# A change to a kernel

A Trainium2 kernel in Tile. Each change is traced through the code before it is run; then its result is given, and at the end why.

## The kernel

This version passes the check below. Parts that the changes do not touch are left out, as marked.

~~~python
from contextlib import ExitStack
import concourse.bass as bass
import concourse.tile as tile
from concourse import mybir
from concourse.bass import ds
from concourse.masks import make_identity
from concourse._compat import with_exitstack
F32 = mybir.dt.float32
F32R = mybir.dt.float32r
BF16 = mybir.dt.bfloat16
F8 = mybir.dt.float8e4
I32 = mybir.dt.int32
I16 = mybir.dt.int16
AF = mybir.ActivationFunctionType
OP = mybir.AluOpType
AX = mybir.AxisListType
PSUM = bass.MemoryType.PSUM
DRAM = bass.MemoryType.DRAM
DVE = mybir.EngineType.DVE
POOL = mybir.EngineType.Pool
PE = mybir.EngineType.PE
ACT = mybir.EngineType.Activation
SLOPE = 0.2
EPS = 1e-5
# ... lines 25 to 37 stand in the diff
    tc: tile.TileContext,
    x, src, dst,
    W1, a_src1, a_dst1, b1, g1, be1, Wr1, br1,
    W2, a_src2, a_dst2, b2, g2, be2, Wr2, br2,
    out,
):
    pool = ctx.enter_context(tc.tile_pool(name="flag", bufs=1))
    flag = pool.tile([1, 1], I32, name="flag")
    in_order(tc, x, src, dst, W1, a_src1, a_dst1, b1, g1, be1, Wr1, br1,
             W2, a_src2, a_dst2, b2, g2, be2, Wr2, br2, out, flag)
# ... lines 48 to 59 left out
):
    nc = tc.nc
    N, D = x.shape
    E = src.shape[0]
    H, C1 = a_src1.shape
    HC = H * C1
    C2 = W2.shape[1]
    P = 128
    NB = -(-N // P)
    LAST = N - (NB - 1) * P
    Q = 125
    F = E // Q
    NK1, NK2 = D // 128, HC // 128
# ... lines 73 to 83 stand in the diff
        return min(GB * P, N - gi * GB * P)
    def tiles_of(b):
        return J if b < NB - 1 else JL
    const = ctx.enter_context(tc.tile_pool(name="const", bufs=1))
    dram = ctx.enter_context(tc.tile_pool(name="dram", bufs=1, space=DRAM))
    table1 = dram.tile([N, HC], F32, name="table1")
    table2 = dram.tile([N, C2], F32, name="table2")
    h0T_d = dram.tile([NG, 128, NK1, GB * P], F32, name="h0T_d")
# ... lines 92 to 104 stand in the diff
    ident_b = const.tile([128, 128], BF16, name="ident_b")
    nc.vector.tensor_copy(ident_b, ident)
    ones_r = const.tile([2, P], F32R, name="ones_r")
    nc.vector.tensor_scalar(ones_r, ident[0:2, :P], 0.0, 1.0, op0=OP.mult, op1=OP.add)
    eps = const.tile([128, 1], F32, name="eps")
    nc.vector.memset(eps, EPS)
    iota_i = const.tile([128, 128], I32, name="iota_i")
    nc.gpsimd.iota(iota_i, pattern=[[1, 128]], base=0, channel_multiplier=0)
    iota_f = const.tile([128, 128], F32, name="iota_f")
    nc.vector.tensor_copy(iota_f, iota_i)
    node_i = const.tile([128, 1], I32, name="node_i")
# ... lines 116 to 122 stand in the diff
    at_last = const.tile([128, NB], I32, name="at_last")
    quarter_i = const.tile([128, 1], I32, name="quarter_i")
    nc.vector.tensor_scalar(quarter_i, node_i, 5, None, op0=OP.logical_shift_right)
    quarter_f = const.tile([128, 1], F32, name="quarter_f")
    nc.vector.tensor_copy(quarter_f, quarter_i)
    mine = const.tile([128, 4], BF16, name="mine")
    nc.vector.tensor_scalar(mine, iota_f[:, :4], quarter_f, None, op0=OP.is_equal)
    asad1 = const.tile([P, NB, 2 * H], F32, name="asad1")
    asad2 = const.tile([P, NB, 2], F32, name="asad2")
    for t in (asad1, asad2):
        nc.gpsimd.memset(t[:, NB - 1, :], 0.0)
    mark = const.tile([128, 1], F32, name="mark")
    flag_f = const.tile([1, 1], F32, name="flag_f")
    def bcast(vec, n, parts=P):
        return bass.AP(tensor=vec.tensor, offset=vec.offset, ap=[[0, parts], [1, n]])
# ... lines 138 to 151 left out
    def split_biases(pool):
# ... lines 153 to 160 left out
        nc.vector.tensor_sub(lo, v, hi.bitcast(F32))
        for i, t in enumerate((hi, lo)):
            nc.sync.dma_start(parts_d[i, :].rearrange("(p c) -> p c", p=128), t.bitcast(F32))
    def bias_rows(pool, name):
# ... lines 165 to 172 stand in the diff
        ti = pool.tile(shape, I32, name=name + "i")
        nc.vector.tensor_copy(ti, t)
        q = pool.tile(shape, F32, name=name + "q")
        nc.vector.tensor_copy(q, ti)
        nc.vector.scalar_tensor_tensor(t, q, -float(by), v, op0=OP.mult, op1=OP.add)
        up = pool.tile(shape, F32, name=name + "u")
        nc.vector.tensor_scalar(up, t, float(by), None, op0=OP.is_ge)
        nc.vector.tensor_add(q, q, up)
        nc.vector.tensor_scalar(up, t, 0.0, None, op0=OP.is_lt)
        nc.vector.tensor_sub(q, q, up)
        nc.vector.scalar_tensor_tensor(t, q, -float(by), v, op0=OP.mult, op1=OP.add)
        return q, t
    def edge_list(ep, pe):
        d_i = ep.tile([Q, F + 1], I32, name="d_i")
        nc.sync.dma_start(d_i[:, :F], dst.rearrange("(p f) -> p f", f=F))
        nc.sync.dma_start(d_i[:Q - 1, F:], dst.rearrange("(p f) -> p f", f=F)[1:, 0:1])
        end = ep.tile([1, 1], I32, name="end")
        nc.vector.memset(end, -1)
# ... lines 191 to 291 stand in the diff
                yield
            for t, to in ((k16, rel_s), (s16, idx_s)):
                tf = ep.tile([NB, S], F32, tag="tf", name="tf")
                nc.vector.tensor_copy(tf, t)
                yield
                pt = pe.tile([128, 512], F32, name="pe")
                for j in range(J):
                    nc.tensor.transpose(pt[:, j * NB:(j + 1) * NB], tf[:, j * 128:(j + 1) * 128], ident[:NB, :NB])
                for _ in range(3):
                    yield
                nc.vector.tensor_copy(to.rearrange("p (b j) -> p j b", j=J),
                                      pt[:, :J * NB].rearrange("p (j b) -> p j b", b=NB))
            hi_i = ep.tile([128, NB * J], I32, name="hi_i")
            nc.vector.tensor_scalar(hi_i, idx_s, P.bit_length() - 1, None, op0=OP.logical_shift_right)
            for o, e, j in CLASSES:
# ... lines 307 to 353 stand in the diff
        nc.vector.scalar_tensor_tensor(p, iota_f[:, :NB], float(J), p, op0=OP.mult, op1=OP.add)
        nc.vector.tensor_copy(at_last, p)
    def folded(tmp, heads, cols, a_s, a_d, q):
        t = tmp.tile([128, 4, heads * cols], F32, name="ab")
        for i, a in enumerate((a_s, a_d)):
            q.dma_start(t[:, i, :], bcast(a, heads * cols, 128))
        return [t[:, i, :] for i in range(4)]
    def fold(abs_, w, nk, heads, cols, to):
        for h in range(heads):
            cs = slice(h * cols, (h + 1) * cols)
            for k in range(nk):
                for m in range(2):
                    nc.vector.scalar_tensor_tensor(abs_[2 + m][:, cs], w[:, k, cs], 1.0, abs_[m][:, cs],
                                                   op0=OP.mult, op1=OP.mult,
                                                   accum_out=to[:, k, m * heads + h:m * heads + h + 1])
# ... lines 369 to 371 left out
        P = z.shape[0]
# ... lines 373 to 377 left out
        for _ in range(apart):
# ... lines 379 to 381 left out
        for _ in range(apart // 2 + 1):
# ... lines 383 to 386 left out
    def parts_of(pool, v, n, name):
        part = pool.tile([P, 3, n], BF16, name=name, bufs=1)
# ... lines 389 to 394 left out
    def window(pool, b):
        t = pool.tile([128, WIN], I16, name="near", bufs=3)
        for q in range(4):
            o = b * S + 512 * q
            nc.sync.dma_start(t[32 * q:32 * q + 32], rel16_d[o:o + WIN][None, :].to_broadcast([32, WIN]))
        return t
    def one_hot(pool, list_, n, name, bufs=3):
        oh = pool.tile([128, n], BF16, name=name, bufs=bufs)
        nc.vector.tensor_scalar(oh, list_, node_f, None, op0=OP.is_equal)
        return oh
    def by_quarter(t, v, n, heads):
        for i in range(3):
            nc.vector.tensor_tensor(t[:, :, :, i, :], v(i)[:, :, None, :].to_broadcast([P, n, 4, 2 * heads]),
# ... lines 408 to 420 stand in the diff
        for j0 in range(0, J, G):
            n = min(G, J - j0)
            pq = pp.tile([128, 512], F32, name="pq", bufs=nq)
            q = pq[:, :n * heads * NB].rearrange("p (j h b) -> p j h b", h=heads, b=NB)
            for j in range(n):
                o = POS.index(j0 + j) * 128
# ... lines 427 to 435 left out
    def weights(heads, own, al, alo_d, sr, rows, pp, nq, fill, steps):
        R, G = heads * NB, group_of(heads)
# ... lines 438 to 444 left out
        keep = sr.tile([R, S + 2], BF16, name="keep")
# ... lines 446 to 449 left out
        def to_rows(t, n_fill):
            for j0 in range(0, J, 4):
                n = min(4, J - j0)
                pq = pp.tile([128, 512], F32, name="pq", bufs=nq)
# ... lines 454 to 459 left out
        def to_slots(t, then, n_fill):
            for j0 in range(0, J, G):
                n = min(G, J - j0)
                pq = pp.tile([128, 512], F32, name="pq", bufs=nq)
# ... lines 464 to 478 left out
        nc.vector.scalar_tensor_tensor(fl(al), fl(al), SLOPE, fl(al), op0=OP.mult, op1=OP.max)
# ... lines 480 to 496 left out
        nc.vector.tensor_mul(al, al, s)
        nc.vector.tensor_scalar(eo, eo, 2.0, None, op0=OP.mult)
        alo = own.rearrange("p j v b -> p (j v b)")[:, :NB * J * (heads + 1)].rearrange(
            "p (b j c) -> p b j c", j=J, c=heads + 1)
        for o, e, j in CLASSES:
            nc.vector.tensor_tensor(alo.rearrange("p b j c -> p j c b")[:, j::4, :heads, :], eo[:, o:e], s[:, o:e], OP.mult)
        nc.scalar.activation(alo[:, :, :, heads], rel_s.rearrange("p (b j) -> p b j", j=J), AF.Copy)
# ... lines 504 to 510 stand in the diff
        def filled(n):
            for _ in range(n):
                next(fill, None)
        a_s, a_d = own[:, :, 0, :], own[:, :, 1, :]
        C = WIN // 128
        R = 4 * NB
        pen = sr.tile([R, WIN + 1], BF16, name="pen")
        for q in range(4):
            nc.sync.dma_start(pen[q * NB:(q + 1) * NB], bass.AP(
# ... lines 520 to 526 left out
        for c0 in range(0, C, 4):
            n = min(4, C - c0)
            pq = pp.tile([128, 512], F32, name="pq", bufs=3)
# ... lines 530 to 532 left out
            nc.scalar.activation(xs[:, c0 * 128:(c0 + n) * 128], pq[:R, :n * 128], AF.Copy)
# ... lines 534 to 536 left out
        nc.vector.tensor_add(al, al, a_d)
        leaky(al)
        nc.vector.tensor_tensor_scan(fw, pen[:, 0:WIN], xs, -BIG, op0=OP.add, op1=OP.max)
        nc.vector.tensor_tensor_scan(bw[:, ::-1], pen[:, 1:WIN + 1][:, ::-1], xs[:, ::-1], -BIG, op0=OP.add, op1=OP.max)
        nc.vector.tensor_max(fw, fw, bw)
# ... lines 542 to 555 stand in the diff
        nc.scalar.activation(share, al, AF.Exp)
        nc.vector.tensor_sub(eo, eo, m)
        nc.scalar.activation(eo, eo, AF.Exp)
        nc.vector.tensor_scalar(ends[:, :, :, 1], al, -1.0, None, op0=OP.is_ge)
        nc.vector.scalar_tensor_tensor(ends[:, :, :, 2], eo, 2.0, ends[:, :, :, 1], op0=OP.mult, op1=OP.mult)
    def sums(heads, cols, table, al, alo_d, ahead, lag, gp, pp, end, more, pace):
# ... lines 562 to 575 left out
        def finish(b, own, pa, ao):
# ... lines 577 to 580 left out
            if heads == 1:
                at = pa[:r, 1, f:f + 3]
# ... lines 583 to 613 left out
        with tc.manual_schedule(engines={PE, ACT, DVE}):
            for b in range(NB):
                own = gp.tile([128, width], F32, name="own", bufs=3)
# ... lines 617 to 659 left out
    with tc.tile_pool(name="m1", bufs=1) as mp:
        al1 = mp.tile([128, J, H, NB], F32, name="al1")
# ... lines 662 to 673 left out
        with tc.tile_pool(name="h0", bufs=1) as hp, tc.tile_pool(name="pm1", bufs=1, space=PSUM) as pm1, \
                ExitStack() as right, tc.manual_schedule(engines={PE}):
            w1 = mp.tile([128, NK1, W1C], F32, tag="W", name="w1")
# ... lines 677 to 680 left out
            own = so.tile([128, J, 2 * H, NB], F32, name="own")
            tabs = so.tile([P, 3, H, NB], BF16, name="tabs")
            cnt = so.tile([128, NB], F32, name="cnt")
            with tc.tile_pool(name="w1", bufs=1) as wp, tc.tile_pool(name="d1", bufs=2) as dp, \
                    tc.tile_pool(name="pd1", bufs=1, space=PSUM) as pp, \
# ... lines 686 to 707 left out
                def flip(b):
                    gi, o = b // GB, (b % GB) * P
                    if o == 0:
                        h0[gi] = (hp if gi < EARLY else wp).tile([128, NK1, cols_of(gi)], F32, name=f"h0_{gi}")
                    r = rows_of(b)
                    xt = ring[:r, b % AHEAD]
                    for k0 in range(0, NK1, 3):
                        pt = pp.tile([128, 4, 128], F32, name="pt", bufs=3)
                        for k in range(3):
                            nc.tensor.transpose(pt[:, k, :r], xt[:, (k0 + k) * 128:(k0 + k + 1) * 128],
                                                ident[:r, :r])
                        nc.scalar.activation(h0[gi][:, k0:k0 + 3, o:o + r], pt[:, :3, :r], AF.Relu)
                    if b + AHEAD < NB:
                        fetch(b + AHEAD)
                    if gi >= EARLY and (b % GB == GB - 1 or b == NB - 1):
                        nc.sync.dma_start(h0T_d[gi][:, :, :o + r], h0[gi])
# ... lines 724 to 753 left out
                def fold_w2():
                    with tc.tile_pool(name="wf", bufs=2, side="right", reuse_waits="tile") as fp:
# ... lines 756 to 774 left out
                def own_lookups():
                    with tc.tile_pool(name="sd1", bufs=1, side="right", reuse_waits="tile") as sb:
# ... lines 777 to 808 left out
                def beside():
                    with tc.tile_pool(name="fa", bufs=1, side="right", reuse_waits="tile") as ap:
# ... lines 811 to 813 left out
                    with tc.tile_pool(name="el", bufs=1, side="right", reuse_waits="tile") as ep:
# ... lines 815 to 871 left out
            scr = mp.tile([128, 2 * S], F32, tag="W", name="scr")
            with tc.tile_pool(name="pq1", bufs=1, space=PSUM) as pp:
                with tc.tile_pool(name="sb1", bufs=1) as sb:
                    n = J * H * NB
                    pick = scr[:, :n].rearrange("p (j h b) -> p j h b", h=H, b=NB)
                    for b in range(NB):
                        for _ in range(4 + b % 2):
                            next(fill, None)
                        t = sb.tile([128, S], I16, name="s", bufs=2)
                        nc.sync.dma_start(t, slo16_d[b * S:(b + 1) * S][None, :].to_broadcast([128, S]))
                        ohs = one_hot(sb, t, S, "ohs")
                        nc.gpsimd.dma_start(hot_d[b, :, :S], ohs)
                        ohh = sb.tile([128, J, NB], BF16, name="ohh", bufs=3)
# ... lines 885 to 896 stand in the diff
                with tc.tile_pool(name="sr1", bufs=1) as sr:
                    weights(H, own, al1, alo1_d, sr, scr, pp, 4, fill, (16, 14, 18, 22))
                for _ in fill:
                    pass
        with tc.tile_pool(name="w2", bufs=1, reuse_waits="tile") as wp, tc.tile_pool(name="e1", bufs=2, reuse_waits="tile") as ep, \
                tc.tile_pool(name="g1", bufs=1, reuse_waits="tile") as gp, tc.tile_pool(name="pg1", bufs=1, space=PSUM) as pp:
            w2 = mp.tile([128, NK2, R2], F32, tag="W", name="w2")
# ... lines 904 to 931 left out
            def later():
                for gi in range(EARLY, NG):
                    yield from residual(gi)
            nc.vector.tensor_copy(w2[:, :, C2:], wa2)
            def end1(b, z, _):
# ... lines 937 to 945 left out
                def flip(k0):
                    pt = pp.tile([128, 512], F32, name="p2", bufs=2).rearrange("p (k n) -> p k n", n=128)
                    for k in range(4):
                        nc.tensor.transpose(pt[:, k, :r], z[:, (k0 + k) * 128:(k0 + k + 1) * 128], ident[:r, :r])
                    return pt
                def turn(k0, pt):
                    for k in range(4):
# ... lines 953 to 964 stand in the diff
                halves = [(0, 384), (384, R2 - 384)]
                pms = [pp.tile([128, 512], F32, name="p2", bufs=2)[:r] for _ in range(2)]
                for k in range(NK2):
                    for pm, (o, n) in zip(pms, halves):
# ... lines 969 to 971 left out
                        yield
                for pm, (o, n) in zip(pms, halves):
                    nc.scalar.activation(row[:, o:o + 384], pm[:, :384], AF.Copy)
# ... lines 975 to 981 stand in the diff
        ends2 = mp.tile([128, J, NB, 3], F32, name="ends2")
        nc.vector.memset(ends2[:, :, :, 0:1], 1.0)
        ball_r = bias_rows(mp, "ball_r")
# ... lines 985 to 1011 left out
        def ahead_of(first, end, apart):
            load(first)
            load(first + 1)
            for b in range(first, end):
                load(b + 2)
                yield from residual(b, apart)
        wr2 = mp.tile([128, NK2, C2], F32, name="wr2")
        with tc.tile_pool(name="ps2", bufs=1, space=PSUM, reuse_waits="tile") as pp:
            fill = ahead_of(0, FIRST, 5)
# ... lines 1021 to 1029 stand in the diff
                    tabd = sb.tile([P, NB, 4, 3, 2], BF16, name="tabd", bufs=1)
                    v = lambda i: part[:, i, :].rearrange("p (b v) -> p b v", v=2)
                    by_quarter(tabd, v, NB, 1)
# ... lines 1033 to 1043 stand in the diff
                        if b == 5:
# ... lines 1045 to 1051 stand in the diff
                for _ in fill:
                    pass
        more = ahead_of(FIRST, NB, 3)
        each = (NB - FIRST) * (NK2 + 3) / ((NB - 1.5) * len(ROUNDS))
        with tc.tile_pool(name="w3", bufs=1, reuse_waits="tile") as wp, tc.tile_pool(name="e2", bufs=2, reuse_waits="tile") as ep, \
                tc.tile_pool(name="g2", bufs=1, reuse_waits="tile") as gp, tc.tile_pool(name="pg2", bufs=1, space=PSUM, reuse_waits="tile") as pp:
# ... lines 1058 to 1079 left out
):
    nc = tc.nc
    N, D = x.shape
    E = src.shape[0]
    H, C1 = a_src1.shape
    HC = H * C1
    C2 = W2.shape[1]
    P = 125
    NB = N // P
    NT = E // P
    TB = 5
# ... lines 1091 to 1095 left out
    NI = NB * KB
    assert NI % P == 0
    NIK = NI // P
    const = ctx.enter_context(tc.tile_pool(name="const", bufs=1))
    state = ctx.enter_context(tc.tile_pool(name="state", bufs=1))
    dram = ctx.enter_context(tc.tile_pool(name="dram", bufs=1, space=DRAM))
    table1 = dram.tile([N, R1], F32, name="table1")
# ... lines 1103 to 1106 left out
    ident = const.tile([128, 128], F32, name="ident")
# ... lines 1108 to 1110 left out
    iota_i = const.tile([P, P], I32, name="iota_i")
    nc.gpsimd.iota(iota_i, pattern=[[1, P]], base=0, channel_multiplier=0)
    iota_f = const.tile([P, P], F32, name="iota_f")
# ... lines 1114 to 1125 left out
        return bass.AP(tensor=vec.tensor, offset=vec.offset, ap=[[0, parts], [1, n]])
    def rows(t, b):
        return t[b * P:(b + 1) * P, :]
    def edges_prologue():
        with tc.tile_pool(name="ep", bufs=1) as ep, tc.tile_pool(name="epp", bufs=1, space=PSUM) as epp:
# ... lines 1131 to 1136 left out
                pt = epp.tile([P, NT], F32, name="pt" + name)
# ... lines 1138 to 1149 left out
            node_i = ep.tile([NB, 1], I32, name="node_i")
# ... lines 1151 to 1178 left out
            tri = ep.tile([NB, 2, NB], F32, name="tri")
# ... lines 1180 to 1203 left out
            first = ep.tile([P, 1, NB], F32, name="first")
# ... lines 1205 to 1278 left out
    def attend(heads, cols, R, table):
# ... lines 1280 to 1286 left out
        with tc.tile_pool(name="gp", bufs=1) as gp, tc.tile_pool(name="lw", bufs=2) as lw, \
                tc.tile_pool(name="lp", bufs=1, space=PSUM) as lp:
# ... lines 1289 to 1343 left out
                pq = lp.tile([P, TB, 2 * heads], F32, name="pq")
# ... lines 1345 to 1381 left out
    with tc.tile_pool(name="w1", bufs=1) as wp, tc.tile_pool(name="d1", bufs=2) as dp:
# ... lines 1383 to 1483 left out
~~~

## The check

Each version is built for the chip and then run in the instruction-level simulator with its race detector on. The run must end, and the outputs must be finite and agree with the reference within bounds. A version can fail by a data race, a semaphore race, a deadlock, NaN or inf, wrong values, a read of memory that it has not written, or a refusal by the build. The simulator fills memory that was never written with NaN and refuses most reads of bytes that still belong to an earlier tile. Tile gives a tile its slot at its first write; tiles of one tag take their slots in the order in which the code first writes them, while other ready work may be reordered; a deadlock over slots is found when the kernel is built. The race detector takes semaphore waits and drains, with what follows from them, as order. Queue order serves between TensorE's matmuls and transposes, except in the row-tile case below; on another engine it does not order a compute instruction's write after an earlier compute instruction's read, whatever the distance. It also counts as data races, when nothing orders them, two engines on one PSUM bank and 32-partition quadrant, reads included; two matmuls from different row tiles of one tiling mode into one bank and quadrant; and two Pool instructions in which different Q7 cores both read or both write the same 16 partitions, the cores being counted from each operand's start partition. A wait on an engine's compute instruction covers its earlier compute instructions. Most reads of SBUF or PSUM bytes last written under another tensor's name are refused, padding included.

## Change 1, to the kernel above

~~~diff
--- before.py
+++ after.py
@@ -25,13 +25,14 @@
 BIG = 1e30
 J = 17
 S = J * 128
-QUARTERS = [(0,), (0,), (0,), (0, 1), (0, 1), (1,), (1,), (1, 2), (1, 2), (2,), (2,), (2, 3), (2, 3), (3,), (3,), (3,), (3,)]
-ROUNDS = [(0, 5, 9, 14), (1, 6, 10, 15), (2, 7, 13), (3, 11), (4, 12), (8, 16)]
+QUARTERS = [(0,), (0,), (0,), (0,), (0, 1), (1,), (1,), (1,), (1, 2), (2,), (2,), (2,), (2, 3), (3,), (3,), (3,), (3,)]
+ROUNDS = [(0, 5, 9, 13), (1, 6, 10, 14), (4, 11, 15), (2, 8, 16), (3, 7, 12)]
 CODE = 4096
-WIN = 768
-FROM = [0, 5, 10, 14]
-POS = [FROM[(j + 1) % 4] + (j + 1) // 4 - 1 for j in range(J)]
-CLASSES = [(0, 4, 3), (4, 9, 0), (9, 13, 1), (13, 17, 2)]
+WIN = 640
+FROM = [0, 5, 9, 13]
+POS = [FROM[j % 4] + j // 4 for j in range(J)]
+CLASSES = [(0, 5, 0), (5, 9, 1), (9, 13, 2), (13, 17, 3)]
+HOT = 3264
 @with_exitstack
 def preln_gat2_kernel(
     ctx: ExitStack,
@@ -73,11 +74,12 @@
     R2 = C2 + 2
     GB = 4
     NG = (NB + GB - 1) // GB
-    JL = min(J, -(-LAST * (E // N) // 128))
-    SI = S + P
-    SEC = 4
-    L = S // SEC
-    assert F * Q == E and SEC * NB <= 128 and L * SEC == S and N < CODE and (NB + 1) * P * CODE < 1 << 24
+    JL = 4 * -(-LAST // 32)
+    NQ = 4 * NB
+    W = WIN + 64
+    EV = -(-E // 32)
+    assert F * Q == E and NQ <= 128 and N < CODE - 2 and (NB + 1) * P * CODE < 1 << 24
+    assert HOT >= S + WIN + J * NB
     def rows_of(b):
         return P if b < NB - 1 else LAST
     def cols_of(gi):
@@ -92,13 +94,14 @@
     r1T_d = dram.tile([NB, 128, NK2, P], F32, name="r1T_d")
     h1T_d = dram.tile([NB, 128, NK2, P], F32, name="h1T_d")
     alo1_d = dram.tile([128 * NB * J, H + 1], F32, name="alo1_d")
-    pk_d = dram.tile([E + SI], I32, name="pk_d")
-    rel16_d = dram.tile([P + NB * S], I16, name="rel16_d")
+    pk_d = dram.tile([EV * 32 + W], I32, name="pk_d")
+    views_d = dram.tile([EV, W], I32, name="views_d")
+    rel16_d = dram.tile([NB * S], I16, name="rel16_d")
     src16_d = dram.tile([NB * S], I16, name="src16_d")
     slo16_d = dram.tile([NB * S], I16, name="slo16_d")
     keep_d = dram.tile([H * NB, S + 2], BF16, name="keep_d")
-    near_d = dram.tile([P + NB * S + 2], BF16, name="near_d")
-    hot_d = dram.tile([NB, 128, S + WIN + J * NB], F8, name="hot_d")
+    near_d = dram.tile([NB * S + 2], BF16, name="near_d")
+    hot_d = dram.tile([NB, 128, HOT], F8, name="hot_d")
     parts_d = dram.tile([2, C2], F32, name="parts_d")
     ident = const.tile([128, 128], F32, name="ident")
     make_identity(nc, ident)
@@ -116,7 +119,8 @@
     nc.gpsimd.iota(node_i, pattern=[[0, 1]], base=0, channel_multiplier=1)
     node_f = const.tile([128, 1], F32, name="node_f")
     nc.vector.tensor_copy(node_f, node_i)
-    starts = const.tile([1, NB], I32, name="starts")
+    view = const.tile([128, 1], I32, name="view")
+    ahead_s = const.tile([128, 1], F32, name="ahead_s")
     rel_s = const.tile([128, NB * J], F32, name="rel_s")
     idx_s = const.tile([128, NB * J], I32, name="idx_s")
     hi_s = const.tile([128, NB * J], F32, name="hi_s")
@@ -165,8 +169,6 @@
         t = pool.tile([2, C2], F32R, name=name)
         nc.sync.dma_start(t.bitcast(F32), parts_d)
         return t
-    def start_of(b):
-        return nc.values_load(starts[0:1, b:b + 1], engines=[POOL], min_val=0, max_val=E)
     def divided(pool, v, shape, name, by=P):
         t = pool.tile(shape, F32, name=name + "t")
         nc.vector.tensor_scalar(t, v, 1.0 / by, -0.5 + 0.5 / by, op0=OP.mult, op1=OP.add)
@@ -191,101 +193,166 @@
         nc.sync.dma_start(d_i[Q - 1:, F:], end)
         s_i = ep.tile([Q, F], I32, name="s_i")
         nc.sync.dma_start(s_i, src.rearrange("(p f) -> p f", f=F))
-        pad = ep.tile([128, SI // 128], I32, name="pad")
+        tail = EV * 32 + W - E
+        pad = ep.tile([1, tail], I32, name="pad")
         nc.vector.memset(pad, NB * P * CODE)
-        nc.sync.dma_start(pk_d[E:].rearrange("(p f) -> p f", p=128), pad)
-        none = ep.tile([1, P], I16, name="none")
-        nc.vector.memset(none, P)
-        nc.sync.dma_start(rel16_d[:P], none)
+        nc.sync.dma_start(pk_d[E:], pad)
         yield
         d_f = ep.tile([Q, F + 1], F32, name="d_f")
         nc.vector.tensor_copy(d_f, d_i)
         s_f = ep.tile([Q, F], F32, name="s_f")
         nc.vector.tensor_copy(s_f, s_i)
-        cnt = ep.tile([Q, NB + 2], F32, name="cnt")
-        nc.vector.memset(cnt, 0.0)
         own = ep.tile([Q, F], F32, name="own")
         nc.vector.tensor_tensor(own, d_f[:, :F], s_f, OP.is_equal)
         end_ = ep.tile([Q, F], F32, name="end_")
         nc.vector.tensor_tensor(end_, d_f[:, :F], d_f[:, 1:], OP.not_equal)
         nc.vector.tensor_tensor(own, own, end_, OP.mult)
-        nc.vector.tensor_reduce(cnt[:, NB + 1:], own, axis=AX.X, op=OP.add)
+        nc.vector.tensor_scalar(s_f, s_f, 1.0, None, op0=OP.add)
         nc.vector.scalar_tensor_tensor(s_f, own, float(CODE - 1), s_f, op0=OP.mult, op1=OP.max)
         pk = ep.tile([Q, F], I32, name="pk")
         nc.vector.scalar_tensor_tensor(pk, d_f[:, :F], float(CODE), s_f, op0=OP.mult, op1=OP.add)
         nc.sync.dma_start(pk_d[:E].rearrange("(p f) -> p f", f=F), pk)
-        d16 = ep.tile([Q, F], I16, name="d16")
-        nc.vector.tensor_copy(d16, d_f[:, :F])
-        for b in range(1, NB):
-            if b % 9 == 1:
-                yield
-            less = ep.tile([Q, F], BF16, name="less", bufs=3)
-            nc.vector.tensor_scalar(less, d16, float(b * P), 0.0, op0=OP.is_lt, op1=OP.add,
-                                    accum_out=cnt[:, b:b + 1])
+        nc.gpsimd.dma_start(views_d, bass.AP(tensor=pk_d.tensor, offset=pk_d.offset, ap=[[32, EV], [1, W]]))
+        yield
+        cnt = ep.tile([Q, NQ + 3], F32, name="cnt")
+        first = ep.tile([Q, 1], I32, name="first")
+        nc.vector.tensor_scalar(first, d_i[:, 0:1], 5, None, op0=OP.logical_shift_right)
+        mark = ep.tile([Q, 6], F32, name="marks")
+        for i in range(3):
+            nc.vector.tensor_scalar(mark[:, i:i + 1], first, float(i + 1), None, op0=OP.add)
+        below = ep.tile([Q, 2], F32, name="below")
+        nc.vector.tensor_scalar(mark[:, 3:6], mark[:, 0:3], 32.0, None, op0=OP.mult)
+        for i in range(2):
+            less = ep.tile([Q, F], BF16, name="less", bufs=2)
+            nc.vector.tensor_scalar(less, d_f[:, :F], mark[:, 3 + i:4 + i], 0.0, op0=OP.is_lt, op1=OP.add,
+                                    accum_out=below[:, i:i + 1])
+        NT = NQ + 1
+        nc.vector.tensor_scalar(cnt[:, :NT], iota_f[:Q, :NT], mark[:, 2:3], float(F), op0=OP.is_ge, op1=OP.mult)
+        part = ep.tile([Q, NT], F32, name="part")
+        for i in range(2):
+            nc.vector.tensor_scalar(part, iota_f[:Q, :NT], mark[:, i:i + 1], below[:, i:i + 1],
+                                    op0=OP.is_equal, op1=OP.mult)
+            nc.vector.tensor_add(cnt[:, :NT], cnt[:, :NT], part)
+        yield
+        nc.vector.tensor_reduce(cnt[:, NT:NT + 1], own, axis=AX.X, op=OP.add)
         down = ep.tile([Q, F], F32, name="down")
         nc.vector.tensor_tensor(down, d_f[:, :F], d_f[:, 1:], OP.is_gt)
-        nc.vector.tensor_reduce(cnt[:, NB:NB + 1], down, axis=AX.X, op=OP.add)
+        nc.vector.tensor_reduce(cnt[:, NT + 1:], down, axis=AX.X, op=OP.add)
+        nc.vector.tensor_tensor(below[:, 0:1], d_f[:, F - 1:F], mark[:, 5:6], OP.is_ge)
+        nc.vector.scalar_tensor_tensor(cnt[:, NT + 1:], below[:, 0:1], 2.0, cnt[:, NT + 1:], op0=OP.mult, op1=OP.add)
         ones = ep.tile([Q, 1], F32, name="ones")
         nc.vector.memset(ones, 1.0)
         p_c = pe.tile([128, 512], F32, name="pe")
-        nc.tensor.matmul(p_c[:1, :NB + 2], ones, cnt, start=True, stop=True)
+        nc.tensor.matmul(p_c[:1, :NQ + 3], ones, cnt, start=True, stop=True)
         yield
-        tot = ep.tile([1, NB + 2], F32, name="tot")
-        nc.vector.tensor_copy(tot, p_c[:1, :NB + 2])
-        nc.vector.tensor_copy(starts, tot[:, :NB])
-        bad = ep.tile([1, NB + 2], F32, name="bad")
-        nc.vector.tensor_scalar(bad[:, NB:NB + 1], tot[:, NB:NB + 1], 1.0, None, op0=OP.is_gt)
-        nc.vector.tensor_scalar(bad[:, NB + 1:], tot[:, NB + 1:], float(N), None, op0=OP.not_equal)
-        nc.vector.tensor_scalar(bad[:, NB - 1:NB], tot[:, NB - 1:NB], float(E - JL * 128 - LAST), None, op0=OP.is_lt)
-        nc.vector.tensor_sub(bad[:, :NB - 1], tot[:, 1:NB], tot[:, :NB - 1])
-        nc.vector.tensor_scalar(bad[:, :NB - 1], bad[:, :NB - 1], float(SI), None, op0=OP.is_gt)
+        tot = ep.tile([1, NQ + 3], F32, name="tot")
+        nc.vector.tensor_copy(tot, p_c[:1, :NQ + 3])
+        bad = ep.tile([1, NQ + 3], F32, name="bad")
+        nc.vector.memset(bad, 0.0)
+        nc.vector.tensor_scalar(bad[:, NT:NT + 1], tot[:, NT:NT + 1], float(N), None, op0=OP.not_equal)
+        nc.vector.tensor_scalar(bad[:, NT + 1:], tot[:, NT + 1:], 1.0, None, op0=OP.is_gt)
+        size = ep.tile([1, NQ], F32, name="size")
+        nc.vector.memset(size, 32.0 + 512.0)
+        full = LAST // 32
+        o = 4 * (NB - 1) + full
+        nc.vector.memset(size[:, o:], 512.0)
+        nc.vector.memset(size[:, o:o + 1], 512.0 + LAST % 32)
+        nc.vector.tensor_sub(size, tot[:, 1:NT], size)
+        nc.vector.tensor_sub(size, size, tot[:, :NQ])
+        shift = ep.tile([1, NQ], F32, name="shift")
+        nc.vector.memset(shift, 0.0)
+        over = ep.tile([1, NQ], F32, name="over")
+        s4, x4, o4 = [v.rearrange("p (b q) -> p b q", q=4) for v in (shift, size, over)]
+        for q in range(4):
+            nc.vector.tensor_add(o4[:, :, q], s4[:, :, q], x4[:, :, q])
+            if q < 3:
+                nc.vector.tensor_scalar(s4[:, :, q + 1], o4[:, :, q], 0.0, None, op0=OP.max)
+        nc.vector.tensor_scalar(bad[:, :NQ], over, 128.0, None, op0=OP.is_gt)
+        o = 4 * (NB - 1) + JL // 4 - 1
+        nc.vector.tensor_scalar(bad[:, o:o + 1], over[:, o:o + 1], 0.0, None, op0=OP.is_gt)
+        nc.vector.tensor_sub(over, tot[:, :NQ], shift)
+        nc.vector.tensor_scalar(size, over, 0.0, None, op0=OP.is_lt)
+        nc.vector.tensor_max(bad[:, :NQ], bad[:, :NQ], size)
         nc.vector.tensor_reduce(flag_f, bad, axis=AX.X, op=OP.max)
+        nc.vector.tensor_copy(flag, flag_f)
+        at = ep.tile([1, NQ], I32, name="at")
+        nc.vector.tensor_scalar(at, over, 0.0, float(E - 1), op0=OP.max, op1=OP.min)
+        low = ep.tile([1, NQ], I32, name="low")
+        nc.vector.tensor_scalar(low, at, 31, None, op0=OP.bitwise_and)
+        two = ep.tile([1, 2, NQ], F32, name="two")
+        nc.vector.tensor_copy(two[:, 1], low)
+        nc.vector.tensor_scalar(at, at, 5, None, op0=OP.logical_shift_right)
+        nc.vector.tensor_copy(two[:, 0], at)
+        p_c = pe.tile([128, 512], F32, name="pe")
+        for i in range(2):
+            nc.tensor.matmul(p_c[:NQ, i:i + 1], two[:, i], ones[:1], start=True, stop=True)
+        yield
+        nc.vector.tensor_copy(view[:NQ], p_c[:NQ, 0:1])
+        nc.vector.tensor_scalar(ahead_s[:NQ], p_c[:NQ, 1:2], float(CODE), None, op0=OP.mult)
     def windows(pe):
-        W = L + P
         with tc.tile_pool(name="cw", bufs=1, side="right", reuse_waits="tile") as ep:
-            w = ep.tile([SEC * NB, W], I32, name="w_in")
-            at = bass.AP(tensor=pk_d.tensor, offset=pk_d.offset, ap=[[1, E + 1], [L, SEC], [1, W]])
-            for b in range(NB):
-                nc.gpsimd.dma_start(w[SEC * b:SEC * (b + 1), :], at[ds(start_of(b), 1)].rearrange("a q f -> (a q) f"))
+            n = NQ
+            w = ep.tile([n, W], I32, name="w_in")
+            nc.gpsimd.indirect_dma_start(
+                out=w, out_offset=None, in_=views_d[:, :],
+                in_offset=bass.IndirectOffsetOnAxis(ap=view[:n, 0:1], axis=0))
             base_i = ep.tile([128, 1], I32, name="base_i")
-            shift = (P * CODE).bit_length() - 1
-            nc.vector.tensor_scalar(base_i, node_i, SEC.bit_length() - 1, shift,
-                                    op0=OP.logical_shift_right, op1=OP.logical_shift_left)
+            shift = (32 * CODE).bit_length() - 1
+            nc.vector.tensor_scalar(base_i, node_i, shift, None, op0=OP.logical_shift_left)
             base = ep.tile([128, 1], F32, name="base")
             nc.vector.tensor_copy(base, base_i)
-            most = ep.tile([128, 1], F32, name="most")
-            nc.vector.memset(most, float(P * CODE))
-            nc.vector.memset(most[SEC * (NB - 1):], float(LAST * CODE))
+            q_i = ep.tile([128, 1], I32, name="q_i")
+            nc.vector.tensor_scalar(q_i, node_i, 3, None, op0=OP.bitwise_and)
+            back = ep.tile([128, 1], F32, name="back")
+            nc.vector.tensor_copy(back, q_i)
+            later = ep.tile([128, 1], F32, name="later")
+            nc.vector.tensor_scalar(later, back, 1.0, None, op0=OP.min)
+            nc.vector.scalar_tensor_tensor(back[:n], back[:n], 32.0 * CODE, ahead_s[:n], op0=OP.mult, op1=OP.subtract)
+            tails = ep.tile([n, P], I32, name="tails")
+            nc.vector.memset(tails, 0)
             yield
-            n = SEC * NB
             a = ep.tile([n, W], I32, name="w_a")
-            nc.vector.tensor_scalar(a, w, base[:n], most[:n], op0=OP.subtract, op1=OP.min)
             m = ep.tile([n, W], I32, name="w_m")
+            nc.vector.tensor_scalar(a, w, base[:n], None, op0=OP.subtract)
             nc.vector.tensor_scalar(m, a, CODE - 1, None, op0=OP.bitwise_and)
             nc.vector.scalar_tensor_tensor(w, m, float(CODE - 1), a, op0=OP.is_lt, op1=OP.mult)
-            t = ep.tile([n, W + P], I32, name="w_t")
+            nc.vector.scalar_tensor_tensor(a, w, 0.0, w, op0=OP.is_gt, op1=OP.mult)
+            nc.vector.scalar_tensor_tensor(w, a, float(32 * CODE), a, op0=OP.is_lt, op1=OP.mult)
+            nc.vector.tensor_scalar(a, w, 0.0, ahead_s[:n], op0=OP.is_gt, op1=OP.mult)
+            nc.vector.tensor_add(w, w, a)
+            t = ep.tile([n, W + 32], I32, name="w_t")
             nc.vector.memset(t[:, W:], 0)
+            yield
             s = 1
-            while s <= P:
+            while s <= 32:
                 nc.vector.tensor_scalar(m, w, s * CODE, None, op0=OP.bitwise_and)
                 nc.vector.scalar_tensor_tensor(t[:, :W], m, 0.0, w, op0=OP.is_gt, op1=OP.mult)
                 nc.vector.tensor_sub(a, w, t[:, :W])
                 nc.vector.tensor_add(w, a, t[:, s:s + W])
-                if s in (1, 4, 16):
+                if s in (2, 8):
                     yield
                 s *= 2
+            v = w[:, :WIN]
+            nc.vector.tensor_scalar(a[:, :WIN], v, 0.0, back[:n], op0=OP.is_gt, op1=OP.mult)
+            nc.vector.tensor_add(v, v, a[:, :WIN])
+            nc.sync.dma_start(tails[1:], w[:n - 1, 512:WIN])
             yield
-            nc.vector.tensor_scalar(m, w, CODE - 1, None, op0=OP.bitwise_and)
-            r16 = ep.tile([n, 3, L], I16, name="r16")
-            nc.vector.tensor_scalar(r16[:, 1], m[:, :L], float(N - 1), None, op0=OP.min)
+            nc.vector.scalar_tensor_tensor(w[:, :P], tails, later[:n], w[:, :P], op0=OP.mult, op1=OP.add)
+            r16 = ep.tile([n, 3, WIN], I16, name="r16")
+            nc.vector.tensor_scalar(m[:, :WIN], v, CODE - 1, None, op0=OP.bitwise_and)
+            nc.vector.tensor_scalar(m[:, :WIN], m[:, :WIN], 1.0, 0.0, op0=OP.subtract, op1=OP.max)
+            nc.vector.tensor_scalar(r16[:, 1], m[:, :WIN], float(N - 1), None, op0=OP.min)
             nc.vector.tensor_scalar(r16[:, 2], r16[:, 1], P - 1, None, op0=OP.bitwise_and)
-            nc.vector.tensor_scalar(a, w, CODE.bit_length() - 1, None, op0=OP.logical_shift_right)
-            nc.vector.tensor_copy(r16[:, 0], a[:, :L])
-            for i, d in enumerate((rel16_d[P:], src16_d, slo16_d)):
-                nc.sync.dma_start(d.rearrange("(p f) -> p f", f=L), r16[:, i])
+            nc.vector.tensor_scalar(a[:, :WIN], v, CODE.bit_length() - 1, None, op0=OP.logical_shift_right)
+            nc.vector.scalar_tensor_tensor(m[:, :WIN], v, 0.0, a[:, :WIN], op0=OP.is_gt, op1=OP.add)
+            nc.vector.tensor_scalar(r16[:, 0], m[:, :WIN], 1.0, None, op0=OP.subtract)
+            for i, d in enumerate((rel16_d, src16_d, slo16_d)):
+                for q in range(4):
+                    e = WIN if q == 3 else 512
+                    nc.sync.dma_start(d.rearrange("(b f) -> b f", f=S)[:, 512 * q:512 * q + e], r16[q::4, i, :e])
         with tc.tile_pool(name="wn", bufs=1, side="right", reuse_waits="tile") as ep:
             k16 = ep.tile([NB, S], I16, name="k16")
-            nc.sync.dma_start(k16, rel16_d[P:].rearrange("(b f) -> b f", f=S))
+            nc.sync.dma_start(k16, rel16_d.rearrange("(b f) -> b f", f=S))
             s16 = ep.tile([NB, S], I16, name="s16")
             nc.sync.dma_start(s16, src16_d.rearrange("(b f) -> b f", f=S))
             for _ in range(3):
@@ -307,47 +374,16 @@
                 nc.vector.tensor_copy(hi_s.rearrange("p (b j) -> p b j", j=J)[:, :, o:e],
                                       hi_i.rearrange("p (b j) -> p b j", j=J)[:, :, j::4])
             yield
-            v = rel_s.rearrange("p (b j) -> p b j", j=J)
-            out_ = ep.tile([128, NB, J], F32, name="out_")
-            nc.vector.memset(out_, 0.0)
-            for j in range(J):
-                q = QUARTERS[j][0]
-                if 32 * q > 0:
-                    nc.vector.tensor_scalar(out_[:, :, j], v[:, :, j], float(32 * q), None, op0=OP.is_lt)
-            yield
-            far = ep.tile([128, NB, J], F32, name="far")
-            nc.vector.memset(far, 0.0)
-            for j in range(J):
-                q = QUARTERS[j][-1]
-                if 32 * q + 32 < P:
-                    nc.vector.tensor_scalar(far[:, :, j], v[:, :, j], float(32 * q + 32), None, op0=OP.is_ge)
-            nc.vector.tensor_max(out_, out_, far)
-            bad = ep.tile([128, 2], F32, name="badw")
-            nc.vector.scalar_tensor_tensor(far[:, :NB - 1], v[:, :NB - 1], float(P), out_[:, :NB - 1],
-                                           op0=OP.is_lt, op1=OP.mult)
-            nc.vector.scalar_tensor_tensor(far[:, NB - 1:], v[:, NB - 1:], float(LAST), out_[:, NB - 1:],
-                                           op0=OP.is_lt, op1=OP.mult)
-            nc.vector.memset(bad, 1.0)
-            nc.vector.tensor_reduce(bad[:, 0:1], far.rearrange("p b j -> p (b j)"), axis=AX.X, op=OP.max)
-            yield
-            pt = pe.tile([128, 512], F32, name="pe")
-            nc.tensor.matmul(pt[:1, :1], bad[:, 1:], bad[:, 0:1], start=True, stop=True)
-            for _ in range(3):
-                yield
-            nc.vector.tensor_scalar(flag_f, pt[:1, :1], 0.5, flag_f, op0=OP.is_gt, op1=OP.max)
-            nc.vector.tensor_copy(flag, flag_f)
             keep = ep.tile([NB, S + 2], BF16, tag="tf", name="keep")
             nc.vector.memset(keep, 0.0)
             nc.vector.tensor_tensor(keep[:, 1:S], k16[:, 1:], k16[:, :S - 1], OP.is_equal)
             for h in range(H):
                 nc.sync.dma_start(keep_d[h * NB:(h + 1) * NB, :], keep)
-            nc.sync.dma_start(near_d[P:P + NB * S].rearrange("(b f) -> b f", f=S), keep[:, :S])
-            none = ep.tile([1, P], BF16, name="nearby")
-            nc.vector.memset(none, 0.0)
-            nc.sync.dma_start(near_d[:P], none)
-            nc.sync.dma_start(near_d[P + NB * S:], none[:, :2])
+            nc.sync.dma_start(near_d[:NB * S].rearrange("(b f) -> b f", f=S), keep[:, :S])
+            nc.sync.dma_start(near_d[NB * S:], keep[:1, :2])
     def last_slots(pool, upto):
         nc.vector.tensor_scalar(upto, upto, -1.0, 0.0, op0=OP.add, op1=OP.max)
+        nc.vector.tensor_scalar(upto, upto, float(S - 1), None, op0=OP.min)
         j, p = divided(pool, upto, [128, NB], "ul", 128)
         nc.vector.tensor_scalar(p, p, float(NB * J), None, op0=OP.mult)
         nc.vector.tensor_add(p, p, j)
@@ -408,13 +444,13 @@
                                     mine[:, None, :, None].to_broadcast([P, n, 4, 2 * heads]), OP.mult)
     def own_products(heads, pp, oh, tabd_b, bufs=1):
         n = 6 * heads
-        pd = pp.tile([128, 512], F32, name="pd", bufs=bufs)[:, :(J + 1) * n]
+        pd = pp.tile([128, 512], F32, name="pd", bufs=bufs)[:, :J * n]
         for c in range(WIN // 128):
             o = FROM[c % 4] + c // 4
             nc.tensor.matmul(pd[:, o * n:(o + 4) * n], oh[:, c * 128:(c + 1) * 128],
                              tabd_b.rearrange("p q t v -> p (q t v)"), start=(c == 0), stop=True,
                              skip_group_check=True)
-        return pd.rearrange("p (j t v) -> p v j t", t=3, v=2 * heads)[:, :, 1:]
+        return pd.rearrange("p (j t v) -> p v j t", t=3, v=2 * heads)
     def own_values(own, b, pd):
         nc.vector.tensor_reduce(own[:, :, :, b].rearrange("p j v -> p v j"), pd, axis=AX.X, op=OP.add)
     def source_values(heads, al, b, pp, nq, G, oh, tabs, ohh, pick):
@@ -504,7 +540,7 @@
         nc.sync.dma_start(alo_d.rearrange("(p r) c -> p r c", p=128),
                           alo.rearrange("p b j c -> p (b j) c"))
     def shares(wide, own, share, ends, sr, pp, fill, steps):
-        al = wide[:, 1:]
+        al = wide
         def leaky(v):
             f = v.rearrange("p j b -> p (j b)")
             nc.vector.scalar_tensor_tensor(f, f, SLOPE, f, op0=OP.mult, op1=OP.max)
@@ -542,14 +578,12 @@
         most, edge = [pp.tile([128, 512], F32, name="pq", bufs=3) for _ in range(2)]
         def back(t, o, c):
             nc.tensor.transpose(t[:, o:o + R], fw[:, c * 128:(c + 1) * 128], ident[:R, :R])
-        for o, c in ((0, 4), (5, 5), (4, 1), (9, 2), (13, 3)):
+        for o, c in ((1, 4), (0, 0), (5, 1), (9, 2), (13, 3)):
             back(most, o * NB, c)
-        for o, c in ((0, 0), (4, 5)):
-            back(edge, o * NB, c)
+        back(edge, 0, 4)
         filled(steps[1])
         nc.vector.tensor_max(m, most[:, :J * NB].rearrange("p (j b) -> p j b", b=NB), a_s)
-        nc.vector.tensor_max(m[:, 0:3], m[:, 0:3], edge[:, NB:4 * NB].rearrange("p (j b) -> p j b", b=NB))
-        nc.vector.tensor_max(m[:, 5:8], m[:, 5:8], edge[:, 4 * NB:7 * NB].rearrange("p (j b) -> p j b", b=NB))
+        nc.vector.tensor_max(m[:, 1:4], m[:, 1:4], edge[:, :3 * NB].rearrange("p (j b) -> p j b", b=NB))
         nc.vector.tensor_add(m, m, a_d)
         leaky(m)
         nc.vector.tensor_sub(al, al, m)
@@ -885,12 +919,38 @@
                         nc.vector.tensor_tensor(
                             ohh, iota_f[:, None, :NB].to_broadcast([128, J, NB]),
                             hi_s[:, b * J:(b + 1) * J, None].to_broadcast([128, J, NB]), OP.is_equal)
-                        nc.gpsimd.dma_start(hot_d[b, :, S + WIN:], ohh.rearrange("p j b -> p (j b)"))
+                        nc.gpsimd.dma_start(hot_d[b, :, S + WIN:S + WIN + J * NB], ohh.rearrange("p j b -> p (j b)"))
                         source_values(H, al1, b, pp, 4, group_of(H), ohs, tabs, ohh, pick)
+                of_i = so.tile([128, 128], I32, name="of_i")
+                nc.vector.tensor_scalar(of_i, iota_i, 5, None, op0=OP.logical_shift_right)
+                of_f = so.tile([128, 128], F32, name="of_f")
+                nc.vector.tensor_copy(of_f, of_i)
                 tri = so.tile([128, 128], F32, name="tri")
                 nc.vector.tensor_scalar(tri, iota_f, node_f, None, op0=OP.is_ge)
+                same = so.tile([128, 128], F32, name="same")
+                nc.vector.tensor_scalar(same, of_f, quarter_f, None, op0=OP.is_equal)
+                nc.vector.tensor_tensor(tri, tri, same, OP.mult)
+                spot = so.tile([4, 128], F32, name="spot")
+                nc.vector.tensor_scalar(spot, of_f[:4], node_f[:4], None, op0=OP.is_equal)
+                mine_f = so.tile([128, 4], F32, name="mine_f")
+                nc.vector.tensor_copy(mine_f, mine)
+                held_p = pp.tile([128, 512], F32, name="pq", bufs=4)
+                nc.tensor.matmul(held_p[:NB, :4], cnt, mine_f, start=True, stop=True)
+                held = so.tile([NB, 4], F32, name="held")
+                nc.vector.tensor_copy(held, held_p[:NB, :4])
+                begin = so.tile([NB, 4], F32, name="begin")
+                nc.vector.memset(begin, 0.0)
+                for q in range(3):
+                    nc.vector.tensor_add(begin[:, q + 1:q + 2], begin[:, q:q + 1], held[:, q:q + 1])
+                    nc.vector.tensor_scalar(begin[:, q + 1:q + 2], begin[:, q + 1:q + 2], 512.0 * (q + 1), None,
+                                            op0=OP.max)
+                begin_p = pp.tile([128, 512], F32, name="pq", bufs=4)
+                nc.tensor.transpose(begin_p[:4, :NB], begin, ident[:NB, :NB])
+                turned = so.tile([4, NB], F32, name="turned")
+                nc.vector.tensor_copy(turned, begin_p[:4, :NB])
                 upto_p = pp.tile([128, 512], F32, name="pq", bufs=4)
-                nc.tensor.matmul(upto_p[:, :NB], tri, cnt, start=True, stop=True)
+                nc.tensor.matmul(upto_p[:, :NB], tri, cnt, start=True, stop=False)
+                nc.tensor.matmul(upto_p[:, :NB], spot, turned, start=False, stop=True)
                 upto = so.tile([128, NB], F32, name="upto")
                 nc.vector.tensor_copy(upto, upto_p[:, :NB])
                 last_slots(so, upto)
@@ -953,12 +1013,10 @@
                         nc.scalar.activation(hT[:, k0 + k, :r], pt[:, k, :r], AF.Relu,
                                              bias=be1_c[:, k0 + k:k0 + k + 1], scale=g1_c[:, k0 + k:k0 + k + 1])
                     nc.vector.tensor_add(hT[:, k0:k0 + 4, :r], hT[:, k0:k0 + 4, :r], rt[:, k0:k0 + 4, :r])
-                first = flip(0)
+                halves = flip(0), flip(4)
                 yield
-                turn(0, first)
-                second = flip(4)
-                yield
-                turn(4, second)
+                turn(0, halves[0])
+                turn(4, halves[1])
                 nc.sync.dma_start(h1T_d[b][:, :, :r], hT[:, :, :r])
                 yield
                 row = ep.tile([P, C2], F32, name="row2")[:r]
@@ -975,7 +1033,7 @@
                     if n > 384:
                         nc.vector.tensor_copy(asad2[:r, b, :], pm[:, 384:n])
                 store_rows(nc.sync, table2, b, row)
-            sums(H, C1, table1, al1, alo1_d, 15, 1, gp, pp, end1, later(), (0, 0, 0.5, 2.5, 2.0, 1.5))
+            sums(H, C1, table1, al1, alo1_d, 15, 1, gp, pp, end1, later(), (0, 0, 0.8, 2.3, 3.4))
     with tc.tile_pool(name="m2", bufs=1, reuse_waits="tile") as mp, \
             tc.tile_pool(name="pr2", bufs=1, space=PSUM, reuse_waits="tile") as pr:
         al2 = mp.tile([128, J, 1, NB], F32, name="al2")
@@ -1021,9 +1079,8 @@
             with tc.tile_pool(name="so2", bufs=1, side="right", reuse_waits="tile") as so, \
                     tc.manual_schedule(engines={PE}):
                 own = so.tile([128, J, 2, NB], F32, name="own")
-                wide = so.tile([128, J + 1, NB], F32, name="wide")
-                nc.vector.memset(wide[:, 0], 0.0)
-                al = wide[:, 1:, None, :]
+                wide = so.tile([128, J, NB], F32, name="wide")
+                al = wide[:, :, None, :]
                 with tc.tile_pool(name="sb2", bufs=2, side="right", reuse_waits="tile") as sb:
                     part = parts_of(sb, asad2.rearrange("p b v -> p (b v)"), NB * 2, "part")
                     tabs = sb.tile([P, 3, 1, NB], BF16, name="tabs", bufs=1)
@@ -1033,11 +1090,11 @@
                     for i in range(3):
                         nc.vector.tensor_copy(tabs[:, i], v(i)[:, :, :1].rearrange("p b h -> p h b"))
                     for b in range(NB):
-                        hot = sb.tile([128, S + WIN + J * NB], F8, name="hot", bufs=4)
-                        nc.sync.dma_start(hot, hot_d[b])
+                        hot = sb.tile([128, HOT], F8, name="hot", bufs=4)
+                        nc.sync.dma_start(hot[:, :S + WIN + J * NB], hot_d[b, :, :S + WIN + J * NB])
                         pick = sb.tile([128, J, 1, NB], F32, name="pick")
                         source_values(1, al, b, pp, 3, J, hot, tabs,
-                                      hot[:, S + WIN:].rearrange("p (j b) -> p j b", b=NB), pick)
+                                      hot[:, S + WIN:S + WIN + J * NB].rearrange("p (j b) -> p j b", b=NB), pick)
                         own_values(own, b, own_products(1, pp, hot[:, S:S + WIN], tabd[:, b]))
                         if 1 <= b <= NK2:
                             nc.sync.dma_start(wr2[:, b - 1, :], Wr2[(b - 1) * 128:b * 128, :])
@@ -1045,7 +1102,7 @@
                             load(0)
                         if b > NB - 5:
                             next(fill)
-                        if b == NB - 7:
+                        if b == NB - 2:
                             behind = nc.gpsimd.tensor_copy(mark, al[:, 0, 0, b:b + 1]).ins
                 with tc.tile_pool(name="sr2", bufs=1, side="right", reuse_waits="tile") as sr:
                     shares(wide, own, al2[:, :, 0, :], ends2, sr, pp, fill, (5, 4))
~~~

### Trace

1. The hunks in order.
 - Constants: `WIN` 768 to 640, new `FROM`, `POS`, `CLASSES`, `QUARTERS`, five `ROUNDS`, `HOT`.
 - Sizes: `JL`, `NQ`, `W`, `EV`. DRAM tiles `pk_d`, `views_d`, `rel16_d`, `near_d`, `hot_d`; const tiles `view` and `ahead_s`.
 - `edge_list`: per-quarter counts, and starts placed on partitions by a matmul.
 - `windows`: one indirect gather, 32-node compaction, `tails`. The far check is removed.
 - `last_slots` clamp, `own_products` width, `shares` transposes.
 - `tri`, `spot`, `begin` for `upto`. `flip` order in `end1`, pace list, `wide` with J columns, partial `hot` load, `behind` at NB-2.

2. Sizes. N is not printed. `most[:, :J * NB]` within 512 columns needs NB <= 30, and the `HOT` assert, 3264 - 2816 = 448 >= 17*NB, needs NB <= 26. Trial value N=3000: NB=24, LAST=56, NQ=96, NT=97, and E=51000 gives F=408, EV=1594. `iota_f[:Q, :NT]` stays inside 128 columns for every NB <= 26.

3. Do the counts come out right? Column k of `cnt` must be the number of edges in a partition with dst below 32k. For k <= first it is 0. At first+1 and first+2 the accumulators `below` supply it, and from first+3 it is F. A partition reaching first+3 raises `cnt[:, NT+1:]` by 2, so the flag is set. At 408 edges a partition spans about 24 nodes, so the flag stays clear. The matmul reads columns 0..NQ+2: `:NT`, `NT` and `NT+1:` write all 99.

4. Is a start exact? `size` becomes count - 544, the 32 self edges being dropped later. In the last block, o=93 holds 512+24 and later quarters hold 512. `over` = shift + excess, and `shift` of the next quarter is max(over, 0). All four `o4` slices are written before `over` is read. `at` is clamped to 0..E-1, so `view` <= 1593 and is inside `views_d`. The two matmuls into `p_c[:NQ, 0:1]` and `[:, 1:2]` both start. The Trainium skill's PSUM page says a start clears bits and not data; neither column accumulates, so the second leaves the first intact.

5. Does `views_d` overrun `pk_d`? Its last row ends at 32*1593+704, below 32*1594+704. `pk_d[:E]` and `pk_d[E:]` cover the source, and both writes precede the copy in program order. The gather's n rows take `view[:n]`, written for exactly NQ partitions.

6. Compaction. An entry is d*4096+src+1, and 4095 marks the self edge. After `base` is subtracted, negatives, self edges and values >= 32*CODE go to 0. The pad NB*P*CODE minus the last base is exactly 32*CODE and is also zeroed. Adding low*CODE makes the move distance d_rel+low <= 62, covered by bits 1..32. Both the distance and the free gap before an entry grow together, so no two entries meet. The highest source needed is 639+62=701, inside W=704. `t` holds W+32 columns and its tail is memset, so `t[:, 32:32+W]` is written.

7. Quarter joining. `back` is q*32*CODE - low*CODE, giving the node inside the block. `tails[1:]` takes columns 512..639, 128 wide, and row 0 is memset. `later` cancels the tail at q=0. The overflow of quarter q fills slots 0..shift-1 of the next, where raw entries belonged to the earlier quarter and were zeroed. The DMA reads 512..639 while DVE writes 0..127: disjoint bytes. All integers stay below 2^24.

8. Is every slot written? Slices 512, 512, 512, 640 sum to 2176=S. Source rows `q::4` step partitions in dim 0 only, the form the DMA page allows. Empty slots get rel -1 and source 0: finite, and no `node_f` matches -1.

9. `near_d` is read to 1536+641 past a block's start. The last block reaches index NB*S, written from `keep[:1, 0]`=0. Every other overrun meets the next block's zero. `window` ends exactly at (b+1)*S.

10. `own_products`: c=0..3 write positions 0-3, 5-8, 9-12, 13-16, and c=4 writes 1-4. Position 4 has no earlier write in this group, but c=0's start cleared the whole bank's bits, so it is overwritten; 1-3 accumulate. `POS[c+4q]` = FROM[c%4]+c//4+q agrees. Width 17*24=408 fits at four heads.

11. `shares`: in `most`, (1,4) then (0,0) leaves position 4 from c=4 and 0-3 from c=0. `edge[:, :3*NB]` carries c=4 of q=0..2, folded into `m[:, 1:4]`. A node crossing a window start has its full maximum in the earlier window, and the max keeps it. The forward transposes of `wide` are left out; nothing printed contradicts the shared position scheme.

12. `ROUNDS` names 0..16 once each. Tiles 4, 8, 12 carry two quarters, where an overflow of at most 128 can lie. JL=8 in the last block; `over` above 0 at o=93 is flagged, and about 384+shift against 512 does not reach it.

13. `upto`: `held` is [NB,4], `begin` repeats the max(.., 512(q+1)) rule, `tri` counts inside the quarter, and `spot` adds the quarter's beginning. The K=4 matmul has start=False after a start=True into the same columns. Three `pq` tiles are taken in PE order; each is read by DVE with no need of a later PE instruction.

14. `flip(0), flip(4)` hold both `p2` slots across a yield. Can this lock? If a generator run in that yield took a `p2` tile and evacuated it on ACT before `turn`, it would. The two `pms` come only after both turns. The lines of `residual` are left out. The printed lines show no third holder.

15. `hot`: only the first S+WIN+J*NB columns are loaded, and only they are sliced as `S:S+WIN` and `S+WIN:...`. `behind` at b=NB-2 reads column b of `al` after that trip's source values, and is set inside the loop for later use. `wide[:, 0]` is now real data, and its memset went with the pad column.

16. Flag and space. `flag` is written in `edge_list` after `flag_f`, and the removed far check was its only other printed writer. The `el` pool grows by some KiB (`pad` on one partition about 2.8 KiB, small rows about 4 KiB, less `d16` and one `less`). `so` grows about 2 KiB. The pool totals cannot be formed.

17. Weighing. No printed line yields a fault. The riskiest new access is the gather from `views_d`; it closes by the clamp on `at` and the full cover of `pk_d`. Remaining doubt lies in unprinted space totals and in the `p2` slots. The forecast is that the version passes.

Verdict before the run: it passes the check (chance of passing: 77 in 100).

### Result

The version passed the check. It also gave the right result on a Trainium2 chip.

## Why change 1 passed

A near version produced NaN or inf:

~~~text
NonfiniteError: hot_d_77 has 2944 nan elements, 0.7046568627450981%
~~~

From that version to this one:

~~~diff
--- before.py
+++ after.py
@@ -1092,5 +1092,5 @@
                     for b in range(NB):
                         hot = sb.tile([128, HOT], F8, name="hot", bufs=4)
-                        nc.sync.dma_start(hot, hot_d[b])
+                        nc.sync.dma_start(hot[:, :S + WIN + J * NB], hot_d[b, :, :S + WIN + J * NB])
                         pick = sb.tile([128, J, 1, NB], F32, name="pick")
                         source_values(1, al, b, pp, 3, J, hot, tabs,
~~~

The easiest place to break is the padded row of `hot_d`. `HOT = 3264` makes each row wider than its data. The printed writers fill `hot_d[b, :, :S]` and `hot_d[b, :, S + WIN:S + WIN + J * NB]`; the writer of the `WIN` middle columns is left out. Nothing printed fills the rest of the row.

The near version loaded whole rows with `nc.sync.dma_start(hot, hot_d[b])`. Its message fits this exactly: 2944 elements at 0.70466% make 417,792 = 128 × 3264, one block of `hot_d`. 2944 / 128 = 23 columns per partition. S + WIN = 2176 + 640 = 2816, and 3264 - 2816 - 17·NB = 23 gives NB = 25. The message gives a count and no positions, but the exact fit also says that the middle columns were written.

This version loads `hot[:, :S + WIN + J * NB]` from the same span, 3241 columns. The printed uses stop there: `hot[:, S:S + WIN]`, `hot[:, S + WIN:S + WIN + J * NB]`, and `hot` passed to `source_values`, whose offsets `POS.index(j0 + j) * 128` stay below S. So the 23 padding columns are neither read in DRAM nor used in SBUF. The deciding rule is the check's: memory never written is filled with NaN. In the near version no printed use takes the padding, so its wrong was the load itself.

The trace in hindsight. The forecast was right. Step 15 decided it: it matched the loaded columns to the slices used. It did not say that the row's tail in `hot_d` has no writer, which is the reason the partial load matters, and step 17 named the `views_d` gather as the riskiest access instead. The trial NB=24 was labelled as such; the near message gives 25, so NQ is 100 and the padding 23 columns. Step 14 rested on left-out lines of `residual`, step 16 on pool totals that cannot be formed, and step 11 on left-out forward transposes. The pass settles the `p2` slots and the space for the build, and the chip run gave right values.

To carry over. When a DRAM scratch row is padded past its data, compare the columns that the writers fill with the columns that each load reads, not only with the columns used afterwards.
